# A change to a kernel

A Trainium2 kernel in raw Bass. Each change is traced through the code before it is run; then its result is given, and at the end why.

## The inputs

From the reference program:

~~~python
kernel_name = 'mk_gnn_preln_d4_gnn_r16_9e0f8b'
~~~

The reference program's inputs, by name, type and shape:

~~~text
x: float32 [6250, 96]
src: int32 [100000]
dst: int32 [100000]
L0_gnn_qW: float32 [96, 96]
L0_gnn_kW: float32 [96, 96]
L0_gnn_vW: float32 [96, 96]
L1_gnn_W: float32 [96, 96]
L1_gnn_b: float32 [96]
L3_gnn_W1: float32 [96, 96]
L3_gnn_b1: float32 [96]
L3_gnn_W2: float32 [96, 96]
L3_gnn_b2: float32 [96]
~~~

## The kernel

This version passes the check below. Parts that the changes do not touch are left out, as marked.

~~~python
from contextlib import ExitStack
import concourse.bass as bass
from concourse import mybir
ALU = mybir.AluOpType
ACT = mybir.ActivationFunctionType
AX = mybir.AxisListType
F32, F16, BF16, F8 = mybir.dt.float32, mybir.dt.float16, mybir.dt.bfloat16, mybir.dt.float8e4
I32, U16, U8 = mybir.dt.int32, mybir.dt.uint16, mybir.dt.uint8
P = 128
NODES, EDGES, D, HEADS = 6250, 100000, 96, 4
DH = D // HEADS
TILES = -(-NODES // P)
LAST = NODES - (TILES - 1) * P
GROUP = 2 * P
GROUPS = -(-NODES // GROUP)
WIDE = GROUPS * GROUP
PAIRS = (TILES + 1) // 2
BTILES = 2 * PAIRS
RUN = 36
# ... lines 20 to 25 left out
CHUNK = 5
CHUNKS = GROUPS // CHUNK
CP = 2 * CHUNKS
# ... lines 29 to 32 left out
BANK = 4
UP = -(-GROUPS // BANK)
HOMES = 5
# ... lines 36 to 38 left out
SLOT = RING * BANK * GROUP
# ... lines 40 to 50 left out
class Sig:
    def __init__(self, k, name, start=0):
        self.sem = k.top.enter_context(k.nc.semaphore(name))
        self.base = start
        if start:
            k.pe.sem_inc(self.sem, start)
        k.sigs.append(self)
    def at(self, n):
        return self.base + n
class Beat(Sig):
    def __init__(self, k, name, per, primed=True):
        super().__init__(k, name, per if primed else 0)
        self.per = per
    def at(self, X, e):
        return X * self.per + (e + 1 + self.base)
class Kernel:
    def __init__(self, nc, top):
        self.nc, self.top, self.sigs = nc, top, []
        self.v, self.a, self.pe, self.pool, self.sp = nc.vector, nc.scalar, nc.tensor, nc.gpsimd, nc.sync
    def sig(self, name, start=0):
        return Sig(self, name, start)
    def buf(self, ctx, name, shape, dt):
        return ctx.enter_context(self.nc.sbuf_tensor(name, shape, dt))
    def bank(self, ctx, name, dt=F32):
        return ctx.enter_context(self.nc.psum_tensor(name, [P, 2048 // mybir.dt.size(dt)], dt))
    def settle(self, eng):
        eng.sem_inc(self.spare.sem, 1)
# ... lines 78 to 81 left out
def flat(ap):
    return ap.rearrange("p a d -> p (a d)")
def tiles_of(b):
    return slice(b * RING, (b + 1) * RING)
def signals(k):
    k.spare = k.sig("spare")
    k.const_raw, k.consts, k.ident_b = k.sig("const_raw"), k.sig("consts"), k.sig("ident_b")
    k.x_zero, k.dall_in, k.x_in, k.params_in = (k.sig(x) for x in ("x_zero", "dall_in", "x_in", "params_in"))
    k.below, k.first_ps, k.first, k.edges_in = (k.sig(x) for x in ("below", "first_ps", "first", "edges_in"))
    k.ln_x, k.ln_sum, k.ln_mean, k.ln_cen, k.ln_sq, k.ln_var, k.ln_vare, k.ln_std, k.ln_rstd, k.ln_h = (
        k.sig(x) for x in ("ln_x", "ln_sum", "ln_mean", "ln_cen", "ln_sq", "ln_var", "ln_vare", "ln_std", "ln_rstd",
                           "ln_h"))
    k.lin_tr, k.lin_copied, k.lin_mm, k.lin_out = (k.sig(x) for x in ("lin_tr", "lin_copied", "lin_mm", "lin_out"))
    k.x_plus, k.q_unit, k.q_unit_ps, k.q_root, k.q_scaled, k.q_per, k.q_hi, k.q_lo = (
        k.sig(x) for x in ("x_plus", "q_unit", "q_unit_ps", "q_root", "q_scaled", "q_per", "q_hi", "q_lo"))
    k.bound_in = k.sig("bound_in")
    k.rows_t, k.rows_sb, k.kv_zero = (k.sig(x) for x in ("rows_t", "rows_sb", "kv_zero"))
    k.rows_out = [k.sig(f"rows_out{h}") for h in range(2)]
    k.prepared = k.sig("prepared")
    k.bt, k.val, k.counted, k.before, k.same, k.prod, k.ranked, k.rank, k.hot_r, k.placed, k.slots_out = (
        k.sig(x) for x in ("bt", "val", "counted", "before", "same", "prod", "ranked", "rank", "hot_r", "placed",
                           "slots_out"))
    k.codes, k.decoded, k.planes = k.sig("codes"), k.sig("decoded"), k.sig("planes")
    k.base1, k.full_s, k.full_ps, k.filled_s = (k.sig(x) for x in ("base1", "full_s", "full_ps", "filled_s"))
    attention_signals(k)
    k.most_s, k.most_ps, k.verdict = (k.sig(x) for x in ("most_s", "most_ps", "verdict"))
def constants_and_loads(k, x_in, dst_in, ws):
    v, a, pool, sp = k.v, k.a, k.pool, k.sp
# ... lines 110 to 127 left out
    def sync():
        sp.dma_start(k.dall[:], dst_in.rearrange("(p e) -> p e", p=SCAN)).then_inc(k.dall_in.sem, 16)
# ... lines 130 to 141 left out
def load_edges(k, src_in, dst_in):
    v, a, pe, pool, sp = k.v, k.a, k.pe, k.pool, k.sp
    with ExitStack() as ctx:
# ... lines 145 to 148 left out
        first = k.buf(ctx, "first", [1, GROUPS], I32)
        pc = k.bank(ctx, "pc")
# ... lines 151 to 153 left out
        def gpsimd():
            pool.iota(bound[:], [[GROUP, GROUPS]], base=0, channel_multiplier=0,
                      allow_small_or_imprecise_dtypes=True).then_inc(k.bound_in.sem, 1)
# ... lines 157 to 160 left out
        def vector():
            v.wait_ge(k.dall_in.sem, k.dall_in.at(16))
            v.wait_ge(k.bound_in.sem, k.bound_in.at(1))
# ... lines 164 to 167 left out
            v.wait_ge(k.first_ps.sem, k.first_ps.at(1))
            v.tensor_scalar(first_f[:], pc[0:1, 0:GROUPS], float(STRIDE), float(EDGES - CAP + STRIDE), ALU.mult,
                            ALU.min).then_inc(k.first.sem, 1)
            v.wait_ge(k.first.sem, k.first.at(1))
            v.tensor_scalar(first[:], first_f[:], -float(STRIDE), 0.0, ALU.add, ALU.max).then_inc(k.first.sem, 1)
# ... lines 173 to 180 left out
        def tensor():
            pe.wait_ge(k.consts.sem, k.consts.at(1))
            pe.wait_ge(k.below.sem, k.below.at(2))
            pe.matmul(pc[0:1, 0:GROUPS], k.ones[0:SCAN, 0:1], below[:], start=True, stop=True).then_inc(k.first_ps.sem, 1)
# ... lines 185 to 187 left out
        def scalar():
            a.wait_ge(k.first.sem, k.first.at(2))
# ... lines 190 to 198 left out
        def sync():
            sp.wait_ge(k.first.sem, k.first.at(2))
# ... lines 201 to 207 left out
class Norm:
    def __init__(self, k):
        self.k = k
        self.mean, self.var, self.rstd = k.col
# ... lines 212 to 261 left out
class Linear:
    def __init__(self, k, ctx, name, src, w, cols, bias, finish):
        self.k, self.src, self.w, self.cols, self.finish = k, src, w, cols, finish
        self.rows_in = D + 1 if bias else D
        self.tr = [k.bank(ctx, f"{name}_tr{i}") for i in range(2)]
        self.mm = [k.bank(ctx, f"{name}_mm{i}") for i in range(4)]
# ... lines 268 to 275 left out
    def copies(self, i):
# ... lines 277 to 279 left out
        for h, (j0, j1) in enumerate(((0, 4), (4, RING))):
            a.wait_ge(k.lin_tr.sem, k.lin_tr.at(2 * i + h + 1))
            a.activation(k.aT[i % 2][0:D, j0 * P:j1 * P], self.tr[h][0:D, 0:(j1 - j0) * P],
                         ACT.Copy).then_inc(k.lin_copied.sem, 1)
# ... lines 284 to 327 left out
class Folded:
    PARTS = ((0, 4), (4, RING))
    def __init__(self, k, bank, src, w, ready, eng, finish):
        self.k, self.bank, self.src, self.w, self.ready, self.eng, self.finish = k, bank, src, w, ready, eng, finish
# ... lines 332 to 345 left out
    def copy(self, b, h):
# ... lines 347 to 351 left out
        a.activation(k.aT[h][0:D, 0:(j1 - j0) * P], self.bank[0:D, 0:(j1 - j0) * P], ACT.Copy).then_inc(k.lin_copied.sem, 1)
# ... lines 353 to 360 left out
    def output(self, b, h):
# ... lines 362 to 364 left out
        self.finish(slice(RING * b + j0, RING * b + j1),
                    self.bank[:, 0:(j1 - j0) * D].rearrange("p (t d) -> p t d", d=D)).then_inc(k.lin_out.sem, 1)
# ... lines 367 to 373 left out
class Projection:
    PAIR = 2
    def __init__(self, k, ctx):
        self.k = k
        k.q2 = k.H[:].bitcast(F16)
        self.w2 = k.buf(ctx, "wq_squares", [D, 3 * D], F32)
        self.w = k.buf(ctx, "wq_scaled", [D, 3 * D], F32)
        self.unit = k.buf(ctx, "q_unitb", [P, 3], F32)
        self.per_unit = k.buf(ctx, "q_per_unit", [P, 3], F32)
        self.turned = k.bank(ctx, "q_turned")
        self.out = ctx.enter_context(k.nc.psum_tensor("q_out", [P, self.PAIR, 512], F32))
    def squares(self):
# ... lines 386 to 388 left out
        pe.matmul(self.turned[:, 0:3 * D], k.ones[0:D, :], self.w2[:], start=True, stop=True).then_inc(k.q_unit_ps.sem, 1)
    def roots(self):
        k, v, a, unit = self.k, self.k.v, self.k.a, self.unit
        v.wait_ge(k.q_unit_ps.sem, k.q_unit_ps.at(1))
# ... lines 393 to 397 left out
        a.sqrt(unit[:], unit[:]).then_inc(k.q_root.sem, 1)
    def units(self):
        k, v, a, pe, pool = self.k, self.k.v, self.k.a, self.k.pe, self.k.pool
        unit, per_unit = self.unit, self.per_unit
        v.wait_ge(k.q_root.sem, k.q_root.at(1))
        v.tensor_scalar(unit[:].bitcast(I32), unit[:].bitcast(I32), EXPONENT, None, ALU.bitwise_and).then_inc(k.q_unit.sem, 1)
        v.wait_ge(k.q_unit.sem, k.q_unit.at(4))
        v.tensor_scalar(unit[:], unit[:], 1.0 / TOP, None, ALU.mult).then_inc(k.q_unit.sem, 1)
        v.wait_ge(k.q_unit.sem, k.q_unit.at(5))
        v.reciprocal(per_unit[:], unit[:]).then_inc(k.q_per.sem, 1)
        v.tensor_tensor(k.score_unit[:], unit[:, 0:1], unit[:, 1:2], ALU.mult).then_inc(k.q_per.sem, 1)
        v.tensor_copy(k.v_unit[:], unit[:, 2:3])
        v.wait_ge(k.q_per.sem, k.q_per.at(2))
        v.reciprocal(k.bound[:, 0:1], k.score_unit[:]).then_inc(k.q_per.sem, 1)
        for w in range(3):
            t = v.tensor_scalar(self.w[:, w * D:(w + 1) * D], k.wq[:, w * D:(w + 1) * D], per_unit[0:D, w:w + 1], None,
                                ALU.mult)
        t.then_inc(k.q_scaled.sem, 1)
        v.wait_ge(k.q_per.sem, k.q_per.at(3))
        v.tensor_scalar(k.bound[:, 1:2], k.bound[:, 0:1], -CLIP, None, ALU.mult).then_inc(k.q_per.sem, 1)
        v.wait_ge(k.q_per.sem, k.q_per.at(4))
        v.tensor_scalar(k.bound[:, 0:1], k.bound[:, 0:1], CLIP, None, ALU.mult).then_inc(k.q_per.sem, 1)
        pool.memset(k.kv[:, TILES:BTILES, :, :], 0.0).then_inc(k.kv_zero.sem, 1)
        pe.wait_ge(k.q_scaled.sem, k.q_scaled.at(1))
        a.wait_ge(k.x_plus.sem, k.x_plus.at(BODIES))
# ... lines 423 to 431 left out
    def copy(self, g):
# ... lines 433 to 436 left out
        a.activation(k.aT[g % 2][0:D, 0:n * P], self.turned[0:D, 0:n * P], ACT.Copy).then_inc(k.lin_copied.sem, 1)
# ... lines 438 to 453 left out
        for of, hi, _ in self.places(g):
# ... lines 455 to 470 left out
def bucket_edges(k, projection):
    v, a, pe, pool, sp = k.v, k.a, k.pe, k.pool, k.sp
    with ExitStack() as ctx:
        ti = k.buf(ctx, "ti", [P, GROUPS, RUN], I32)
        base = k.buf(ctx, "base", [P, GROUPS], F32)
# ... lines 476 to 487 left out
        before = [k.buf(ctx, f"before{i}", [P, TILES, 2], BF16) for i in range(2)]
# ... lines 489 to 502 left out
        pt = [projection.turned[:].bitcast(F16)] + [projection.out[:, i, :].bitcast(F16) for i in range(2)]
        pc = k.bank(ctx, "pc2")
# ... lines 505 to 513 left out
        def moved(t, g):
            row = t[:, g, 0:RUN]
            return bass.AP(row.tensor, row.offset, [row.ap[0], [2, TWOS_RUN], [1, RUN]])
        def vector():
# ... lines 518 to 522 left out
            v.wait_ge(k.base1.sem, k.base1.at(2))
# ... lines 524 to 528 left out
            v.tensor_scalar(valid[:], rel[:], float(GROUP - 1), None, ALU.is_le).then_inc(k.prepared.sem, 1)
# ... lines 530 to 575 left out
            v.tensor_reduce(k.filled[:], pc[0:1, 0:2], AX.X, ALU.add).then_inc(k.filled_s.sem, 1)
# ... lines 577 to 611 left out
        def gpsimd():
            pool.iota(base[:], [[GROUP, GROUPS]], base=0, channel_multiplier=0,
                      allow_small_or_imprecise_dtypes=True).then_inc(k.base1.sem, 1)
            pool.memset(tile0[:], 0.0).then_inc(k.base1.sem, 1)
        def tensor():
# ... lines 617 to 626 left out
            for n, (h, i, x) in enumerate((h, i, x) for h, (x0, x1) in enumerate(x_halves) for i in range(2)
# ... lines 628 to 632 left out
                pe.transpose(pt[n // 8 % 3][0:2 * GROUPS, (n % 8) * P:(n % 8 + 1) * P],
                             flat(rows16[:, i, 2 * x:2 * x + 2, :]), identh[:]).then_inc(k.rows_t.sem, 1)
            pe.wait_ge(k.full_s.sem, k.full_s.at(2))
            pe.matmul(pc[0:1, 0:2], k.ones[:, 0:1], k.full[:], start=True, stop=True).then_inc(k.full_ps.sem, 1)
# ... lines 637 to 643 left out
        def tensor_rank(g):
            parts = [same[g % 2][:, j, :].rearrange("p (a t) -> p a t", t=2) for j in range(RUN)]
            parts += [prod[:, :, j, :] for j in range(EVEN, TILES)] + [prod2[:, :, j, :] for j in range(EVEN // 2)]
            to = pr[:, 0:RUN].rearrange("p (a t) -> p a t", t=2)
# ... lines 648 to 664 left out
        def scalar():
            for turn in range(GROUPS + 1):
                g = turn - 1
                if turn:
# ... lines 669 to 671 left out
                    a.activation(rank[:], pr[:, 0:RUN], ACT.Copy).then_inc(k.rank.sem, 1)
                if turn < GROUPS:
# ... lines 674 to 676 left out
                    a.activation(before[turn % 2][:], over(pp[turn % 2][:, 0:TILES], 2), ACT.Copy).then_inc(k.before.sem, 1)
                    projection.copy(turn)
                if turn:
                    a.wait_ge(k.placed.sem, k.placed.at(g + 1))
                    a.activation(placed[:, 0:TILES, g:g + 1], po[:, 0:TILES].unsqueeze(2), ACT.Copy).then_inc(k.slots_out.sem, 1)
                if turn < GROUPS:
                    projection.high(turn)
            for n0 in range(0, 2 * PAIRS, 8):
                n1 = min(n0 + 8, 2 * PAIRS)
                a.wait_ge(k.rows_t.sem, k.rows_t.at(n1))
                a.activation(flat(k.slot_rows[:, n0:n1, :]), pt[n0 // 8 % 3][0:2 * GROUPS, 0:(n1 - n0) * P],
                             ACT.Copy).then_inc(k.rows_sb.sem, 1)
# ... lines 689 to 691 left out
        def spread(eng, h, i):
# ... lines 693 to 695 left out
            to = k.rows_d.rearrange("(x t) i (g e) -> t i g x e", t=2, e=P)
            for odd in range(2):
                eng.dma_start(to[odd, i][:, x0:x1, :], k.slot_rows[odd * GROUPS:(odd + 1) * GROUPS, n0:n0 + x1 - x0, :]
# ... lines 699 to 709 left out
def attention_signals(k):
    k.rows_in = [Beat(k, f"at_rows{i}", 32, primed=False) for i in range(HOMES)]
    k.turned, k.hot, k.hot_d = (Beat(k, f"at_{x}", CP) for x in ("turned", "hot", "hot_d"))
    k.built = Beat(k, "at_built", 2 * GROUPS)
    k.queried, k.scored, k.summed_qk, k.clipped, k.exped = (
        Beat(k, f"at_{x}", CP) for x in ("queried", "scored", "summed_qk", "clipped", "exped"))
    k.taken, k.kv_out = Beat(k, "at_taken", 3 * CP), Beat(k, "at_kv_out", 3 * CP)
    k.slots_s, k.high_d, k.parts_d = (Beat(k, f"at_{x}", n) for x, n in (("slots_s", 2), ("high_d", 2), ("parts_d", 4)))
# ... lines 718 to 725 stand in the diff
    rows = [k.buf(ctx, f"rows{i}", [P, 2, CHUNK * P], F16) for i in range(HOMES)]
    ss = [k.buf(ctx, f"ss{i}", [P, 4, CHUNKS, 2 * TWOS], BF16) for i in range(2)]
    high_d = [k.buf(ctx, f"high_d{i}", [P, CHUNKS * TWOS, HIGH_D, 2], BF16) for i in range(2)]
    low_d = [k.buf(ctx, f"low_d{i}", [P, CHUNKS * TWOS, LOW_D, 2], BF16) for i in range(2)]
    highs, lows = k.buf(ctx, "highs", [P, HIGH_D, 2], BF16), k.buf(ctx, "lows", [P, LOW_D, 2], BF16)
    q2 = [k.buf(ctx, f"q2_{i}", [P, 2, D], F16) for i in range(2)]
# ... lines 732 to 739 left out
    sums = [k.buf(ctx, f"sums{i}", [P, AV], F32) for i in range(2)]
    row = [k.buf(ctx, f"row_{i}", [P, GROUPS, P], U16) for i in range(2)]
    col = [k.buf(ctx, f"col_{i}", [P, GROUPS, P], U16) for i in range(2)]
    rowsum = k.buf(ctx, "rowsum", [P, TILES * UP], F32)
    bits = k.buf(ctx, "bits", [P, TILES * UP], I32)
    most = k.buf(ctx, "most", [P, 2], F32)
# ... lines 746 to 752 stand in the diff
    def lagged(X, c, lag, first, chunks):
        e = c - lag
        if e < 0:
            return () if first else ((X - 1, e + CP),)
        return ((X, e),) if e < chunks else ()
    def units(e):
        g1 = (e % CHUNKS + 1) * CHUNK
        return [(g // BANK + UP * (e // CHUNKS), g - g % BANK, g % BANK + 1)
                for g in range(g1 - CHUNK, g1) if g % BANK == BANK - 1 or g == GROUPS - 1]
    def load_rows(X, e):
        b, i, at = e // CHUNKS, e % HOMES, (e % CHUNKS) * CHUNK * P
        sp.wait_ge(k.turned.sem, k.turned.at(X, e - HOMES))
# ... lines 765 to 785 stand in the diff
            v.wait_ge(k.kv_out.sem, k.kv_out.at(X, 3 * e + n))
        v.wait_ge(k.queried.sem, k.queried.at(X, e))
        v.wait_ge(k.summed_qk.sem, k.summed_qk.at(X, e - 2))
        v.tensor_tensor(qk[i][:].rearrange("p (g d) -> p g d", d=D), pq[:, 0:CHUNK * D].rearrange("p (g d) -> p g d", d=D),
                        kv[i][:, :, 0:D], ALU.mult).then_inc(k.scored.sem, 1)
    def score_sum(X, e):
        i = e % 2
# ... lines 793 to 806 left out
    def factors(X, e):
        b = e // CHUNKS
# ... lines 809 to 814 left out
        high = [P, CHUNKS * TWOS, HIGH_D, 2]
        low = [P, CHUNKS * TWOS, LOW_D, 2]
# ... lines 817 to 822 left out
    def one_hots(X, e):
        b, h, i, c = e // CHUNKS, e % HOMES, e % 2, e % CHUNKS
# ... lines 825 to 827 left out
        v.wait_ge(k.built.sem, k.built.at(X, CHUNK * (e - 1) - 1))
# ... lines 829 to 836 left out
    def vector_step(X, c, first=False, chunks=CP):
        for x, e in lagged(X, c, 2, first, chunks):
            score(x, e)
        for x, e in lagged(X, c, 0, first, chunks):
# ... lines 841 to 868 left out
    def normalize(X, b):
# ... lines 870 to 873 left out
        k.settle(pool)
# ... lines 875 to 878 left out
    def gpsimd_step(X, c, first=False, chunks=CP):
        for x, e in lagged(X, c, 2, first, chunks):
            clip(x, e)
            weigh(x, e)
        for x, e in lagged(X, c, 4, first, chunks):
            if e % CHUNKS == CHUNKS - 1:
                denominate(x, e // CHUNKS)
        for x, e in lagged(X, c, LAG, first, chunks):
            if e % CHUNKS == CHUNKS - 1:
                normalize(x, e // CHUNKS)
    def take(X, e, of):
        i = e % 2
        pe.wait_ge(k.turned.sem, k.turned.at(X, e))
        g0 = (e % CHUNKS) * CHUNK
        for g in of:
# ... lines 894 to 896 left out
            for m in range(2):
                for part in range(2):
                    t = pe.matmul(pk[(3 * e + n) % 2][:, place:place + 2 * D], hT[i][:, 1 + m, g * P:(g + 1) * P],
                                  k.kv[:, 2 * (g0 + g) + m, part, :], start=m == part == 0, stop=m == part == 1)
            if g % 2 == 1 or g == CHUNK - 1:
                t.then_inc(k.taken.sem, 1)
    def query(X, e):
        b, i = e // CHUNKS, e % 2
        pe.wait_ge(k.scored.sem, k.scored.at(X, e - 1))
        if e % CHUNKS == 0:
            pe.wait_ge(k.q_in.sem, k.q_in.at(X, b))
        for g in range(CHUNK):
            for part in range(2):
                t = pe.matmul(pq[:, g * D:(g + 1) * D], hT[i][:, 0, g * P:(g + 1) * P], q2[b][:, part, :],
                              start=part == 0, stop=part == 1)
        t.then_inc(k.queried.sem, 1)
    def total(X, e):
        b, i, g0 = e // CHUNKS, e % 2, (e % CHUNKS) * CHUNK
        pe.wait_ge(k.weighted.sem, k.weighted.at(X, e))
        if g0 == 0:
            pe.wait_ge(k.totalled.sem, k.totalled.at(X, b - 1))
        for g in range(CHUNK):
            t = pe.matmul(pr[:, 0:AV], hs[e % HOMES][:, g, :], wv[i][:, g, :],
                          start=g0 + g == 0, stop=g0 + g == GROUPS - 1)
        t.then_inc(k.summed.sem, 1)
    def build(X, e):
        i, b, g0 = e % 2, e // CHUNKS, (e % CHUNKS) * CHUNK
        pe.wait_ge(k.hot.sem, k.hot.at(X, e))
        pe.wait_ge(k.hot_d.sem, k.hot_d.at(X, e))
        one = hs[e % HOMES][:].rearrange("p g e -> p (g e)").bitcast(BF16).rearrange("p (g e h) -> p g e h", e=P, h=2)
        for g in range(CHUNK):
# ... lines 928 to 937 stand in the diff
            take(x, e, range(4))
            query(x, e)
            take(x, e, range(4, CHUNK))
# ... lines 941 to 961 stand in the diff
        a.wait_ge(k.summed.sem, k.summed.at(X, e - 2))
        a.activation(wv[i][:, :, D:D + HEADS], sc[i][:].rearrange("p (g h) -> p g h", h=HEADS), ACT.Exp,
                     scale=k.score_unit[:]).then_inc(k.exped.sem, 1)
    def copy_q(X, b):
        a.wait_ge(k.queried.sem, k.queried.at(X, CHUNKS * (b + 1) - 1 - CP))
        a.activation(flat(q2[b][:]), k.q2[:, 2 * X + b, :], ACT.Copy).then_inc(k.q_in.sem, 1)
    def copy_kv(X, e):
# ... lines 969 to 971 left out
        for n in range(3):
            count = min(2, CHUNK - 2 * n)
            a.wait_ge(k.taken.sem, k.taken.at(X, 3 * e + n))
            a.activation(flat(kv[i][:, 2 * n:2 * n + count, :]), pk[(3 * e + n) % 2][:, 0:count * 2 * D],
                         ACT.Copy).then_inc(k.kv_out.sem, 1)
    def copy_sums(X, e):
        b = e // CHUNKS
        a.wait_ge(k.summed.sem, k.summed.at(X, e))
        a.wait_ge(k.normed.sem, k.normed.at(X, b - 2))
        a.activation(sums[b][:], pr[:, 0:AV], ACT.Copy).then_inc(k.totalled.sem, 1)
    def scalar_step(X, c, first=False, chunks=CP):
        for x, e in lagged(X, c, 1, first, chunks):
            copy_kv(x, e)
# ... lines 985 to 996 stand in the diff
    def paired(eng, step):
        for c in range(LAG):
            step(0, c, first=True)
        with eng.Fori(0, PAIRS - 1) as X:
            for c in range(LAG, CP):
                step(X, c)
            for c in range(LAG):
                step(X + 1, c)
        for c in range(LAG, last_chunks + LAG + 1):
            step(PAIRS - 1, c, chunks=last_chunks)
    def vector():
# ... lines 1008 to 1016 left out
        v.wait_ge(k.out_c.sem, k.out_c.at(PAIRS - 1, last_tiles * UP - 1))
        v.tensor_copy(bits[:], rowsum[:]).then_inc(k.most_s.sem, 1)
        v.wait_ge(k.normed.sem, k.normed.at(PAIRS - 1, last_tiles - 1))
        v.tensor_reduce(most[:, 1:2], k.odeg[:, 0:TILES], AX.X, ALU.max).then_inc(k.most_s.sem, 1)
        v.wait_ge(k.most_s.sem, k.most_s.at(2))
        v.tensor_scalar(bits[:], bits[:], NIBBLES, None, ALU.bitwise_and)
        v.tensor_scalar(most[:, 1:2], most[:, 1:2], FULLEST, None, ALU.is_gt).then_inc(k.most_s.sem, 1)
        v.wait_ge(k.most_s.sem, k.most_s.at(3))
        v.tensor_reduce(most[:, 0:1], bits[:], AX.X, ALU.max).then_inc(k.most_s.sem, 1)
        v.wait_ge(k.most_s.sem, k.most_s.at(4))
        v.tensor_tensor(k.most[:], most[:, 0:1], most[:, 1:2], ALU.max).then_inc(k.most_s.sem, 1)
# ... lines 1028 to 1036 stand in the diff
    with ExitStack() as ctx:
        pf = k.bank(ctx, "pf")
        high = k.buf(ctx, "highest", [1, 1], F32)
        fits = k.fits
        pe.matmul(pf[0:1, 0:P], k.most[:], k.ident[:], start=True, stop=True).then_inc(k.most_ps.sem, 1)
        v.wait_ge(k.most_ps.sem, k.most_ps.at(1))
        v.tensor_reduce(high[:], pf[0:1, 0:P], AX.X, ALU.max).then_inc(k.verdict.sem, 1)
# ... lines 1044 to 1052 left out
def dense_signals(k):
    k.ring_in = [k.sig(f"ring{r}") for r in range(RING)]
    k.used, k.free, k.done = k.sig("used", RING - 1), k.sig("free", RING), k.sig("done", RING)
    k.u_set, k.exps, k.prods, k.hi, k.res, k.lo, k.hi2, k.res2, k.lo2 = (
        k.sig(x) for x in ("u_set", "exps", "prods", "hi", "res", "lo", "hi2", "res2", "lo2"))
    k.low, k.sums, k.den_ok, k.inv, k.msg = (k.sig(x) for x in ("low", "sums", "den_ok", "inv", "msg"))
    k.agg = k.sig("agg", 1)
    k.deg0, k.deg_sqrt, k.deg_rec, k.deg_end = (k.sig(x) for x in ("deg0", "deg_sqrt", "deg_rec", "deg_end"))
    k.begun, k.part = k.sig("begun"), k.sig("part")
    k.z_sum, k.uf, k.u_hi, k.u_res, k.u_ready = (k.sig(x) for x in ("z_sum", "uf", "u_hi", "u_res", "u_ready"))
    k.ended, k.scaled = k.sig("ended"), k.sig("scaled")
    k.high_s, k.high_t, k.unit, k.unit_ps, k.per_unit = (
        k.sig(x) for x in ("high_s", "high_t", "unit", "unit_ps", "per_unit"))
    k.x_out = k.sig("x_out")
def edge_signals(k):
    k.e_all, k.e_in, k.e_ix, k.e_row = (k.sig(x) for x in ("e_all", "e_in", "e_ix", "e_row"))
    k.e_rel, k.e_hot = k.sig("e_rel", 1), k.sig("e_hot", 1)
    k.e_sum, k.e_acc = k.sig("e_sum", 1), k.sig("e_acc", 1)
    k.e_qk, k.e_score, k.e_clip, k.e_exp, k.e_pub, k.e_rows, k.e_zero = (
        k.sig(x) for x in ("e_qk", "e_score", "e_clip", "e_exp", "e_pub", "e_rows", "e_zero"))
class Blocks:
    def __init__(self, k, ps, U, cols):
        self.k, self.ps, self.U, self.cols = k, ps, U, cols
    def loads(self, p, odd):
        k, sp, i = self.k, self.k.sp, 2 * p + odd
        for r in range(RING):
            if r == RING - 1:
                sp.wait_ge(k.done.sem, k.done.at(RING * i))
            else:
                sp.wait_ge(k.used.sem, k.used.at((RING - 1) * i + r + 1 - (RING - 1)))
            g0 = RING * p + (BANK - 1) * odd
            src = k.c_d[r * RING:(r + 1) * RING, :, g0 * GROUP:(g0 + BANK) * GROUP]
# ... lines 1085 to 1107 left out
        k, sp = self.k, self.k.sp
# ... lines 1109 to 1124 left out
def softmax_dense(k, ps, bank, Y, Ua):
    v, a, pe = k.v, k.a, k.pe
    with ExitStack() as ctx:
# ... lines 1128 to 1202 left out
        def scalar():
            for turn in range(BODIES + 4):
                if turn >= 4:
# ... lines 1206 to 1209 left out
                    a.activation(U[:, t, 3 * D:4 * D], Y[:, t, :], ACT.Copy, scale=LO).then_inc(k.lo2.sem, 1)
                if 3 <= turn < BODIES + 3:
                    b, t = turn - 3, tiles_of(turn - 3)
                    a.wait_ge(k.prods.sem, k.prods.at(b + 1))
                    a.activation(U[:, t, 2 * D:3 * D], Y[:, t, :], ACT.Copy).then_inc(k.hi2.sem, 1)
                if 2 <= turn < BODIES + 2:
# ... lines 1216 to 1219 left out
                    a.activation(U[:, t, 0:D], k.T[:, t, :], ACT.Copy).then_inc(k.hi.sem, 1)
# ... lines 1221 to 1224 left out
        def scalar_sums():
            for i in range(BODIES):
                for j in range(RING):
                    a.wait_ge(k.free.sem, k.free.at(RING * i + j + 1 - RING))
                    a.wait_ge(k.done.sem, k.done.at(RING * i + j + 1))
                    a.activation(lo[:, j, :, :], halves(ps[j])[:, :, 1, :], ACT.Copy, scale=1.0 / LO).then_inc(k.low.sem, 1)
# ... lines 1231 to 1238 left out
                a.activation(Ua[:, tiles, 0:D], k.T[:, tiles, :], ACT.Copy).then_inc(k.hi.sem, 1)
                a.wait_ge(k.res.sem, k.res.at(i + 1))
                a.activation(Ua[:, tiles, D:2 * D], k.T[:, tiles, :], ACT.Copy, scale=LO).then_inc(k.u_ready.sem, RING)
# ... lines 1242 to 1283 left out
def begin(k, b):
# ... lines 1285 to 1288 left out
    v.tensor_scalar(k.H[:, t, :], k.T[:, t, :], ALPHA, None, ALU.mult).then_inc(k.part.sem, 1)
def appnp_dense(k, Ua):
    v, a, pe, sp = k.v, k.a, k.pe, k.sp
    with ExitStack() as ctx:
# ... lines 1293 to 1300 left out
        def loads(n):
            for r in range(RING):
                sp.wait_ge(k.done.sem, k.done.at(RING * n["at"] + r + 1 - RING))
                k.settle(sp)
                sp.dma_start(k.ring[:, r, 0:WIDE], k.t_d[RING * n["body"] + r, :, :]).then_inc(k.ring_in[r].sem, 16)
        def products(n, U):
            for r in range(RING):
                pe.wait_ge(k.free.sem, k.free.at(RING * n["at"] + r + 1 - RING))
                pe.wait_ge(k.ring_in[r].sem, k.ring_in[r].at(16 * n["at"] + 16))
# ... lines 1310 to 1317 left out
        def rows(n):
            for j in range(RING):
# ... lines 1320 to 1329 left out
                v.tensor_tensor(res[j][:], uf[j][:], flat(n["next"][:, tile, 0:D]), ALU.subtract).then_inc(k.u_res.sem, 1)
        def copies(n):
            for j in range(RING):
# ... lines 1333 to 1336 left out
                a.activation(lo[j][:], ps[j][:, D:2 * D], ACT.Copy, scale=1.0 / LO).then_inc(k.low.sem, 1)
                a.wait_ge(k.uf.sem, k.uf.at(of))
                k.settle(a)
                a.activation(flat(n["next"][:, tile, 0:D]), uf[j][:], ACT.Copy).then_inc(k.u_hi.sem, 1)
# ... lines 1341 to 1343 left out
                a.activation(flat(n["next"][:, tile, D:2 * D]), res[j][:], ACT.Copy, scale=LO).then_inc(k.u_ready.sem, 1)
# ... lines 1345 to 1368 left out
def gcn_sums(k, blocks, ps, lo, z, UD, scale, unit, folded, vector_end, scalar_end, ended=None):
# ... lines 1370 to 1385 left out
    def scalar():
        for i in range(BODIES):
            for j in range(RING):
                a.wait_ge(k.free.sem, k.free.at(RING * i + j + 1 - RING))
                a.wait_ge(k.done.sem, k.done.at(RING * i + j + 1))
                a.activation(lo[:, j, :], ps[j][:, D:2 * D], ACT.Copy, scale=1.0 / LO).then_inc(k.low.sem, 1)
# ... lines 1392 to 1409 left out
def gcn_dense(k, ps, bank, U, UD2, high):
    v, a = k.v, k.a
    with ExitStack() as ctx:
# ... lines 1413 to 1433 left out
        def scalar():
            for turn in range(BODIES + 3):
                if turn >= 3:
                    b, t = turn - 3, tiles_of(turn - 3)
                    a.wait_ge(k.res.sem, k.res.at(b + 1))
                    a.activation(U[:, t, D:2 * D], k.T[:, t, :], ACT.Copy, scale=LO).then_inc(k.lo.sem, 1)
                if 2 <= turn < BODIES + 2:
                    b, t = turn - 2, tiles_of(turn - 2)
                    a.wait_ge(k.scaled.sem, k.scaled.at(b + 1))
                    a.activation(U[:, t, 0:D], UD[:, t, :], ACT.Copy).then_inc(k.hi.sem, 1)
# ... lines 1444 to 1465 left out
def gcn_second_dense(k, ps, bank, U, UD, highs, out):
    v, a, pe, sp = k.v, k.a, k.pe, k.sp
    with ExitStack() as ctx:
# ... lines 1469 to 1502 left out
        def scalar():
            for turn in range(BODIES + 1):
                if turn < BODIES:
                    t = tiles_of(turn)
                    a.wait_ge(k.scaled.sem, k.scaled.at(turn + 1))
                    a.activation(U[:, t, 0:D], k.T[:, t, :], ACT.Copy).then_inc(k.hi.sem, 1)
                if turn:
                    b, t = turn - 1, tiles_of(turn - 1)
                    a.wait_ge(k.res.sem, k.res.at(b + 1))
                    a.activation(U[:, t, D:2 * D], k.T[:, t, :], ACT.Copy, scale=LO).then_inc(k.lo.sem, 1)
# ... lines 1513 to 1522 left out
        def store(b):
            n = RING - 1 if b == BODIES - 1 else RING
            sp.wait_ge(k.lin_out.sem, k.lin_out.at(2 * b + 2))
            sp.dma_start(out[RING * b * P:(RING * b + n) * P, :].rearrange("(k p) f -> p k f", p=P),
                         k.X[:, RING * b:RING * b + n, :]).then_inc(k.x_out.sem, 16)
            if n < RING:
                sp.dma_start(out[NODES - LAST:NODES, :], k.X[0:LAST, TILES - 1, :]).then_inc(k.x_out.sem, 16)
# ... lines 1530 to 1532 left out
    sp = k.sp
# ... lines 1534 to 1554 left out
class Edges:
    def __init__(self, k, ctx, src_in, dst_in):
        self.k = k
        self.src = k.buf(ctx, "e_src", [SCAN, COLS], I32)
        self.dst = k.buf(ctx, "e_dst", [SCAN, COLS], I32)
        self.ix = k.buf(ctx, "e_ixb", [SCAN, 2], I32)
        self.rel = k.buf(ctx, "e_relb", [SCAN, 1], F32)
        self.hot = k.buf(ctx, "e_hotb", [SCAN, P], F32)
        self.count0 = k.buf(ctx, "e_count0", [SCAN, P], F32)
        self.row = k.buf(ctx, "e_rowb", [SCAN, 3 * D], F32)
        self.kv = k.buf(ctx, "e_kv", [SCAN, 3 * D], F32)
        self.msg = k.buf(ctx, "e_msg", [SCAN, 2 * D + 1], F32)
        self.sc = k.buf(ctx, "e_sc", [SCAN, HEADS], F32)
        self.acc = k.buf(ctx, "e_accb", [P, TILES, 2 * D + 1], F32)
        self.wide = k.buf(ctx, "e_wide", [P, TILES, 2 * D + 1], F32)
        self.ps = k.bank(ctx, "e_ps")
        self.m_d = k.nc.dram_tensor("e_pairs", [TILES * P, 2 * D + 1], F32).ap()
        self.u_d = k.nc.dram_tensor("e_rows_d", [TILES * P, D], F32).ap()
        k.sp.dma_start(self.src[:], src_in.rearrange("(p e) -> p e", p=SCAN)).then_inc(k.e_in.sem, 16)
        k.sp.dma_start(self.dst[:], dst_in.rearrange("(p e) -> p e", p=SCAN)).then_inc(k.e_in.sem, 16)
        k.v.tensor_scalar(self.count0[:], k.count1[0:SCAN, 0:P], 1.0, None, ALU.subtract).then_inc(k.e_zero.sem, 1)
        for e in (k.v, k.pool):
            e.wait_ge(k.e_in.sem, k.e_in.at(32))
            e.wait_ge(k.e_zero.sem, k.e_zero.at(1))
        k.e_in.base += 32
        k.e_zero.base += 1
    def publish(self, table, rows):
# ... lines 1582 to 1584 left out
        k.sp.wait_ge(k.e_rows.sem, k.e_rows.at(0))
        k.sp.dma_start(table.rearrange("(k p) f -> p k f", p=P), rows).then_inc(k.e_pub.sem, 16)
        for e in (k.v, k.a, k.pool):
            e.wait_ge(k.e_pub.sem, k.e_pub.at(0))
    def sum(self, loads, key, width, attend=False):
# ... lines 1590 to 1592 left out
        def gpsimd():
            pool.wait_ge(k.e_zero.sem, k.e_zero.at(1))
# ... lines 1595 to 1603 left out
        def attention(e):
            q, key_rows, val = self.row[:, 0:D], self.kv[:, D:2 * D], self.kv[:, 2 * D:3 * D]
            v.tensor_tensor(self.msg[:, 0:D], q, key_rows, ALU.mult).then_inc(k.e_qk.sem, 1)
            v.wait_ge(k.e_qk.sem, k.e_qk.at(e + 1))
            v.tensor_reduce(self.sc[:], self.msg[:, 0:D].rearrange("p (h d) -> p h d", d=DH), AX.X,
                            ALU.add).then_inc(k.e_score.sem, 1)
            v.wait_ge(k.e_score.sem, k.e_score.at(e + 1))
            v.tensor_scalar(self.sc[:], self.sc[:], 10.0, -10.0, ALU.min, ALU.max).then_inc(k.e_clip.sem, 1)
            v.memset(self.msg[:, D + HEADS:AV], 1.0)
            v.wait_ge(k.e_exp.sem, k.e_exp.at(e + 1))
            v.tensor_tensor(self.msg[:, 0:D].rearrange("p (h d) -> p h d", d=DH),
                            val.rearrange("p (h d) -> p h d", d=DH), over(self.msg[:, D:D + HEADS], DH), ALU.mult)
        def vector():
            v.memset(self.acc[:, :, 0:width], 0.0).then_inc(k.e_zero.sem, 1)
            v.wait_ge(k.e_zero.sem, k.e_zero.at(1))
            with v.Fori(0, COLS) as e:
# ... lines 1620 to 1627 left out
                with v.Fori(0, TILES) as b:
# ... lines 1629 to 1637 left out
                    part = flat(self.acc[:, bass.ds(b, 1), 0:width])
                    v.tensor_tensor(part, part, self.ps[:, 0:width], ALU.add).then_inc(k.e_acc.sem, 1)
        def scalar():
            with a.Fori(0, COLS) as e:
                a.wait_ge(k.e_clip.sem, k.e_clip.at(e + 1))
                a.activation(self.msg[:, D:D + HEADS], self.sc[:], ACT.Exp).then_inc(k.e_exp.sem, 1)
# ... lines 1644 to 1663 left out
def general_layers(k, x_in, src_in, dst_in, out):
    v, a, sp = k.v, k.a, k.sp
# ... lines 1666 to 1685 left out
    with ExitStack() as ctx:
        E = Edges(k, ctx, src_in, dst_in)
        wide = E.wide
        def step(ins, n=1):
            ins.then_inc(k.e_rows.sem, n)
            k.e_rows.base += n
            v.wait_ge(k.e_rows.sem, k.e_rows.at(0))
# ... lines 1693 to 1707 left out
        v.memset(wide[:, :, 2 * D:2 * D + 1], 1.0).then_inc(k.e_rows.sem, 1)
# ... lines 1709 to 1719 left out
        for x in (k.pe, a):
            x.wait_ge(k.e_rows.sem, k.e_rows.at(0))
# ... lines 1722 to 1728 left out
        v.wait_ge(k.part.sem, k.part.at(0))
        v.sem_inc(k.e_rows.sem, 1)
        for s in range(STEPS):
# ... lines 1732 to 1734 left out
            v.tensor_tensor(k.T, k.T, k.H[:], ALU.add).then_inc(k.e_rows.sem, 1)
        k.e_rows.base += 1
        v.wait_ge(k.e_rows.sem, k.e_rows.at(0))
# ... lines 1738 to 1743 left out
        for name, w, eng, finish in (("e_l3a", k.wl[1], a, relu_to_h), ("e_l3b", k.wl[2], v, relu_add_to_x)):
            v.tensor_tensor(k.T, k.H[:], over(k.dinv[:], D), ALU.mult).then_inc(k.e_rows.sem, 1)
# ... lines 1746 to 1749 left out
            for x in (k.pe, a):
                x.wait_ge(k.e_rows.sem, k.e_rows.at(0))
            linear(k, name, k.T, w, D, True, eng, finish(k))
    store_x(k, out)
def gnn(nc, x_in, src_in, dst_in, qw, kw, vw, w1, b1, w31, b31, w32, b32, out):
    with ExitStack() as top:
# ... lines 1756 to 1759 left out
        v, a, pe, pool, sp = k.v, k.a, k.pe, k.pool, k.sp
        k.rows_d = nc.dram_tensor("slot_rows_d", [BTILES, 2, GROUPS * P], F16).ap()
        k.c_d = nc.dram_tensor("adjacency", [BTILES, P, WIDE], U8).ap()
        k.t_d = nc.dram_tensor("adjacency_t", [BTILES, P, WIDE], U8).ap()
        k.X = k.buf(top, "X", [P, TILES, D], F32)
# ... lines 1765 to 1780 left out
        k.col = [k.buf(top, f"col{i}", [P, TILES], F32) for i in range(3)]
# ... lines 1782 to 1805 left out
        before = [s.base for s in k.sigs]
        with nc.If(dense > 0):
            dense_layers(k, out)
        for s, base in zip(k.sigs, before):
# ... lines 1810 to 1815 left out
def kernel(**inputs):
# ... lines 1817 to 1821 left out
    for name in _INS:
        arr = np.ascontiguousarray(inputs[name])
        arrays[f"in_{name}_dram"] = arr
        args.append(nc.dram_tensor(f"in_{name}_dram", arr.shape, mybir.dt.from_np(arr.dtype), kind="ExternalInput").ap())
    for i, (shape, dtype) in enumerate(_OUTS):
        args.append(nc.dram_tensor(f"out_{i}_dram", shape, mybir.dt.from_np(np.dtype(dtype)), kind="ExternalOutput").ap())
# ... lines 1828 to 1830 left out
~~~

## The check

Each version is built for the chip and then run in the instruction-level simulator with its race detector on. The run must end, and the outputs must be finite and agree with the reference within bounds. A version can fail by a data race, a semaphore race, a deadlock, NaN or inf, wrong values, a read of memory that it has not written, or a refusal by the build. The simulator fills memory that was never written with NaN and refuses most reads of bytes that still belong to an earlier tile. The race detector takes semaphore waits and drains, with what follows from them, as order. Queue order serves between TensorE's matmuls and transposes, except in the row-tile case below; on another engine it does not order a compute instruction's write after an earlier compute instruction's read, whatever the distance. It also counts as data races, when nothing orders them, two engines on one PSUM bank and 32-partition quadrant, reads included; two matmuls from different row tiles of one tiling mode into one bank and quadrant; and two Pool instructions in which different Q7 cores both read or both write the same 16 partitions, the cores being counted from each operand's start partition. A wait on an engine's compute instruction covers its earlier compute instructions. Most reads of SBUF or PSUM bytes last written under another tensor's name are refused, padding included.

## Change 1, to the kernel above

~~~diff
--- before.py
+++ after.py
@@ -718,8 +718,9 @@
     k.weighted, k.summed = Beat(k, "at_weighted", CP), Beat(k, "at_summed", CP)
     k.q_in, k.denom, k.inverse, k.normed = (Beat(k, f"at_{x}", 2) for x in ("q_in", "denom", "inverse", "normed"))
     k.ratio, k.totalled = (Beat(k, f"at_{x}", 2) for x in ("ratio", "totalled"))
-    k.row_out = [Beat(k, f"at_row{b}", 32) for b in range(2)]
-    k.out_c, k.out_t = (Beat(k, f"at_{x}", 2 * UP) for x in ("out_c", "out_t"))
+    k.row_out, k.col_in, k.col_out = ([Beat(k, f"at_{x}{b}", 16 * CHUNKS) for b in range(2)]
+                                      for x in ("row_out", "col_in", "col_out"))
+    k.out_c = Beat(k, "at_out_c", 2 * UP)
     k.av_set = k.sig("av_set")
 def attention_and_adjacency(k, ctx):
     v, a, pe, pool, sp = k.v, k.a, k.pe, k.pool, k.sp
@@ -746,7 +747,6 @@
     pq, pr = k.bank(ctx, "pq"), k.bank(ctx, "pr")
     pk = [k.bank(ctx, f"pk{i}") for i in range(2)]
     pc = [k.bank(ctx, f"pc_{i}") for i in range(2)]
-    pt = [k.bank(ctx, f"pt_{i}") for i in range(2)]
     LAG = 5
     last_tiles = TILES - 2 * (PAIRS - 1)
     last_chunks = last_tiles * CHUNKS
@@ -765,21 +765,34 @@
         k.settle(sp)
         src = k.rows_d[2 * X + b, :, at:at + CHUNK * P]
         sp.dma_start(rows[i][:], src.partition_broadcast(P)).then_inc(k.rows_in[i].sem, 16)
-    def store(X, b):
-        sp.wait_ge(k.out_c.sem, k.out_c.at(X, UP * (b + 1) - 1))
+    def parts(e):
+        u = units(e)
+        return e // CHUNKS, u[0][1], u[-1][1] + u[-1][2], u[-1][0]
+    def send(X, e):
+        b, g0, g1, u = parts(e)
+        c = e % CHUNKS
+        sp.wait_ge(k.out_c.sem, k.out_c.at(X, u))
         k.settle(sp)
-        sp.dma_start(k.c_d[2 * X + b, :, :], flat(row[b][:]).bitcast(U8)).then_inc(k.row_out[b].sem, 16)
-        sp.wait_ge(k.out_t.sem, k.out_t.at(X, UP * (b + 1) - 1))
+        sp.dma_start(k.c_d[2 * X + b, :, g0 * GROUP:g1 * GROUP],
+                     flat(row[b][:, g0:g1, :]).bitcast(U8)).then_inc(k.row_out[b].sem, 16)
+        sp.wait_ge(k.col_out[b].sem, k.col_out[b].at(X, 16 * c + 15 - 16 * CHUNKS))
         k.settle(sp)
-        sp.dma_start(k.t_d[2 * X + b, :, :], flat(col[b][:]).bitcast(U8)).then_inc(k.row_out[b].sem, 16)
+        sp.dma_start_transpose(col[b][:, g0:g1, :], flat(row[b][:, g0:g1, :])).then_inc(k.col_in[b].sem, 16)
+    def send_transposed(X, e):
+        b, g0, g1, _ = parts(e)
+        sp.wait_ge(k.col_in[b].sem, k.col_in[b].at(X, 16 * (e % CHUNKS) + 15))
+        k.settle(sp)
+        sp.dma_start(k.t_d[2 * X + b, :, g0 * GROUP:g1 * GROUP],
+                     flat(col[b][:, g0:g1, :]).bitcast(U8)).then_inc(k.col_out[b].sem, 16)
     def sync_step(X, c, first=False, chunks=CP):
         if first and c == LAG - 1:
             sp.wait_ge(k.rows_out[1].sem, k.rows_out[1].at(64))
         for x, e in lagged(X, c, 0, first, chunks):
             load_rows(x, e)
         for x, e in lagged(X, c, 3, first, chunks):
-            if e % CHUNKS == CHUNKS - 1:
-                store(x, e // CHUNKS)
+            send(x, e)
+        for x, e in lagged(X, c, 5, first, chunks):
+            send_transposed(x, e)
     def score(X, e):
         i = e % 2
         for n in range(3):
@@ -928,10 +941,8 @@
             u, part = (g0 + g) // BANK + UP * b, (g0 + g) % BANK
             if part == 0:
                 pe.wait_ge(k.out_c.sem, k.out_c.at(X, u - 2))
-                pe.wait_ge(k.out_t.sem, k.out_t.at(X, u - 2))
             to = hd[i][:, g // 2, :, :, g % 2].rearrange("p a b -> p (a b)")
-            pe.matmul(pc[u % 2][:, part * P:(part + 1) * P], one[:, g, :, 1], to, start=True, stop=True)
-            pe.matmul(pt[u % 2][:, part * P:(part + 1) * P], to, one[:, g, :, 1], start=True,
+            pe.matmul(pc[u % 2][:, part * P:(part + 1) * P], one[:, g, :, 1], to, start=True,
                       stop=True).then_inc(k.built.sem, 1)
     def tensor_step(X, c, first=False, chunks=CP):
         for x, e in lagged(X, c, 1, first, chunks):
@@ -941,21 +952,16 @@
             build(x, e)
         for x, e in lagged(X, c, 3, first, chunks):
             total(x, e)
-    def evacuate_c(X, e):
+    def evacuate(X, e):
         b = e // CHUNKS
+        if e % CHUNKS == 0:
+            a.wait_ge(k.row_out[b].sem, k.row_out[b].at(X, -1))
+            a.wait_ge(k.col_in[b].sem, k.col_in[b].at(X, -1))
         for u, g, count in units(e):
+            a.wait_ge(k.built.sem, k.built.at(X, GROUPS * b + g + count - 1))
             k.settle(a)
             a.activation(flat(row[b][:, g:g + count, :]), pc[u % 2][:, 0:count * P], ACT.Copy,
                          accum_out=rowsum[:, bass.ds(X * (2 * UP) + u, 1)]).then_inc(k.out_c.sem, 1)
-    def evacuate_t(X, e):
-        b = e // CHUNKS
-        if e % CHUNKS == 0:
-            a.wait_ge(k.row_out[b].sem, k.row_out[b].at(X, -1))
-        for u, g, count in units(e):
-            a.wait_ge(k.built.sem, k.built.at(X, GROUPS * b + g + count - 1))
-            k.settle(a)
-            a.activation(flat(col[b][:, g:g + count, :]), pt[u % 2][:, 0:count * P],
-                         ACT.Copy).then_inc(k.out_t.sem, 1)
     def exponent(X, e):
         i = e % 2
         a.wait_ge(k.clipped.sem, k.clipped.at(X, e))
@@ -985,12 +991,10 @@
         for x, e in lagged(X, c, 4, first, chunks):
             if e % CHUNKS == CHUNKS - 1:
                 copy_sums(x, e)
-        for x, e in lagged(X, c, 1, first, chunks):
-            evacuate_t(x, e)
         for x, e in lagged(X, c, 2, first, chunks):
             exponent(x, e)
         for x, e in lagged(X, c, 1, first, chunks):
-            evacuate_c(x, e)
+            evacuate(x, e)
         for x, e in lagged(X, c, 0, first, chunks):
             if e % CHUNKS == 0:
                 copy_q(x, e // CHUNKS)
@@ -1028,9 +1032,9 @@
     vector(), paired(pool, gpsimd_step), paired(pe, tensor_step), paired(a, scalar_step), paired(sp, sync_step)
     for e in (v, a, pe, pool, sp):
         for b in range(2):
-            e.wait_ge(k.row_out[b].sem, k.row_out[b].at(PAIRS - 1 if b < last_tiles else PAIRS - 2, 31))
+            for s in (k.row_out[b], k.col_out[b]):
+                e.wait_ge(s.sem, s.at(PAIRS - 1 if b < last_tiles else PAIRS - 2, 16 * CHUNKS - 1))
         e.wait_ge(k.normed.sem, k.normed.at(PAIRS - 1, last_tiles - 1))
-        e.wait_ge(k.out_t.sem, k.out_t.at(PAIRS - 1, last_tiles * UP - 1))
         e.wait_ge(k.most_s.sem, k.most_s.at(5))
 def verdict(k):
     v, pe = k.v, k.pe
~~~

### Trace

1. Hunks in order.
 - Signals: `row_out`, `col_in`, `col_out` become pairs of Beats with per = 16*CHUNKS; `out_t` goes.
 - Banks: `pt` goes.
 - Sync: `store` is replaced by `parts`, `send`, `send_transposed`; `col[b]` is now filled by a DMA transpose of `row[b]`. Lags are 3 and 5.
 - `build`: the transposed matmul and the `out_t` wait go; `built` moves to the `pc` matmul.
 - Scalar: `evacuate_c` and `evacuate_t` merge into `evacuate`.
 - `scalar_step`: the earlier evacuation call goes.
 - End waits: `row_out` and `col_out` replace `row_out` and `out_t`.

2. Constants. GROUPS = ceil(6250/256) = 25, CHUNKS = 5, CP = 10, TILES = 49, PAIRS = 25, UP = 7, last_tiles = 1, last_chunks = 5. A new Beat has per 80 and starts at 80, so `at(X, n)` = 80X + n + 81. `units` gives these ranges for e = 0..4: groups 0:4, 4:8, 8:12, 12:20, 20:25, with last u = 0, 1, 2, 4, 6. The ranges tile 0:25 with no gap, so `c_d` and `t_d` are covered over all 6400 bytes.

3. Is the content of `col` the same? Before, `pt` held `to`ᵀ·`one` per group, exactly the transpose of `pc` = `one`ᵀ·`to`. The DMA turns each 128x128 U16 block of `row` if the builder maps [P, n*128] to [P, n, 128] blockwise. The element is 2 bytes, the partitions are 128, the destination is SBUF and the issuer is SP, which meets the Trainium skill's DMA transpose constraints (2-byte dtype, multiple of 16 partitions, HWDGE). Block starts are multiples of 256 bytes within the row. The builder's shape handling is not printed, so no refusal can be argued from it.

4. Does `build` still guard the banks? It waits `out_c.at(X, u - 2)` before part 0, and `pc[u % 2]` is read only by `evacuate`. For chunk 3, u = 4 needs u = 2, evacuated with chunk 2. For chunk 4, u = 6 needs u = 4, from chunk 3. The `built` increment stays one per group, on the last matmul of that group, so `evacuate` at `built.at(X, GROUPS * b + g + count - 1)` covers the unit. The removed `out_t` wait protected `pt` alone.

5. Can the reordered scalar queue block? `exponent` for chunk c-1 now precedes the `built` wait for chunk c. Its `clipped` wait hangs on vector and pool work fed by `queried` and `kv_out`. On PE, the printed `query` call stands before the build of that step, and `copy_kv` is first on scalar. The `summed` wait in `exponent` is two chunks back. No cycle appears in the printed lines.

6. Writing `row[b]` again. At e % 5 == 0 scalar waits `row_out[b].at(X, -1)` = 80X + 80 and the same value on `col_in[b]`. For X = 1 that is 160: the primer 80 plus all five DMAs of 16. The next sends on that b need `out_c` from this very evacuation, so nothing later can contribute. Only full completion reaches 160. Both readers of `row[b]` are covered.

7. Ends. The final sync steps run c = 5..10 with chunks = 5: `send_transposed` reaches e = 4 at c = 9. The tail waits `col_out[0].at(24, 79)` = 2080 = 80 + 25*80, and `col_out[1].at(23, 79)` = 2000 = 80 + 24*80. Both are exact totals. `row_out` is likewise, and no hang comes from the counts.

8. Now the wait between the transpose and its store: `sp.wait_ge(k.col_in[b].sem, k.col_in[b].at(X, 16 * (e % CHUNKS) + 15))`. Which transposes may be in flight when it is tested?
 - Step 3: `send(0, 0)` issues transpose 0 on `col_in[0]`.
 - Step 4: `send(0, 1)` issues transpose 1 on the same semaphore.
 - Step 5: `send(0, 2)` issues transpose 2, then `send_transposed(0, 0)` waits for 80 + 16 = 96.
 Total increments that may arrive before this wait are 48, while the wait asks for 16. Does an earlier wait on SP force transpose 0 to have landed? `load_rows` waits `turned`, `send` waits `out_c` for compute, and `col_out[b].at(0, 16c + 15 - 80)` asks 16, 32, 48, below the primer 80, so it is met at once. None depends on `col_in`. Scalar's `col_in[0]` wait for X = 0 asks 80, also already met.

9. Does queue order on SP help? The Trainium skill's DMA page says completion is not FIFO per issuing engine, that a DMA runs on up to 16 SDMA engines that finish independently, and that two DMAs in flight on one semaphore can fill each other's count, hence its advice of one semaphore per in-flight slot. Thus 96 may be reached by, say, 15 increments of transpose 0 and one of transpose 1. The store to `t_d` of `col[0][:, 0:4, :]` could then read bytes not yet written. `settle(sp)` only increments `spare` and orders nothing here. A middle trip, e = 2 at step 7, asks 128 after transposes 3 and 4 were issued: the same fault. For e = 4 on b = 0, asking 160, no further transpose exists yet, so that one is exact.

10. The reuse wait `col_out[b].at(X, 16 * c + 15 - 16 * CHUNKS)` has the same shape. For X = 1, b = 0, c = 0 it asks 96, while all five stores of X = 0 have been issued. It comes later than step 9. By contrast `rows_in` keeps one semaphore per home, and the old `row_out` was waited only at its full total.

11. Is a crossbar conflict present? All transposes are issued from SP, a single stream, so the two-stream corruption does not apply. PSUM shrinks by two banks, so space eases.

12. Weighing. The fault met first is the `col_in[0]` wait in `send_transposed(0, 0)`: three transposes share one semaphore and a partial count is waited for. It exists on every schedule because nothing printed separates the transposes. It is a wait that different increments can meet, with the unordered read of `col` as its consequence. A semaphore race is the forecast; a data race on `col` is the nearest alternative, and a refusal of the transpose operands is less likely.

Verdict before the run: it fails with a semaphore race (chance of passing: 10 in 100).

### Result

The version failed with a semaphore race.

~~~text
SemaphoreRace: SP (I-7929) waits for semaphore $188 at_col_in0 >= 96, which can be met by SP (I-7877) (incremented it to 96) and also by SP (I-7925) (incremented it to 128): on hardware the wait may pass after either.
~~~

## Trying a fix

Steps 8 and 9 found it: at_col_in0 >= 96 is met by I-7877, the first transpose, or by I-7925, a later one reaching 128. Each transpose must land before the next is issued. Step 10's col_out wait has the same shape and is given the full total.

~~~diff
--- before.py
+++ after.py
@@ -776,5 +776,6 @@
         sp.dma_start(k.c_d[2 * X + b, :, g0 * GROUP:g1 * GROUP],
                      flat(row[b][:, g0:g1, :]).bitcast(U8)).then_inc(k.row_out[b].sem, 16)
-        sp.wait_ge(k.col_out[b].sem, k.col_out[b].at(X, 16 * c + 15 - 16 * CHUNKS))
+        if c == 0:
+            sp.wait_ge(k.col_out[b].sem, k.col_out[b].at(X, -1))
         k.settle(sp)
         sp.dma_start_transpose(col[b][:, g0:g1, :], flat(row[b][:, g0:g1, :])).then_inc(k.col_in[b].sem, 16)
@@ -790,8 +791,8 @@
         for x, e in lagged(X, c, 0, first, chunks):
             load_rows(x, e)
+        for x, e in lagged(X, c, 4, first, chunks):
+            send_transposed(x, e)
         for x, e in lagged(X, c, 3, first, chunks):
             send(x, e)
-        for x, e in lagged(X, c, 5, first, chunks):
-            send_transposed(x, e)
     def score(X, e):
         i = e % 2
~~~

With lag 4 placed before lag 3, SP waits for transpose e before it issues transpose e + 1, so each `col_in` wait counts everything issued so far. At c == 0 all five stores of the previous X on that b are issued and none later, so `col_out` at(X, -1) is exact. No semaphore is added and the final totals stay. The main remaining risk is that the transpose's block layout gives wrong values, which the first fault could have hidden. Chance of passing: 82 in 100.

The patched version passed the check.

The run confirms the patched version in the simulator; it was not run on a chip. The patch cures the fault but orders more than needed: "Each transpose must land before the next is issued" is false, since a semaphore per in-flight transpose would serve too. For the same reason the `col_out` wait does not strictly need the full total: a semaphore per block would serve there. Overlap between transposes is given up, and at c == 0 SP waits for all five earlier stores. The `col_out` hunk was not tested alone, so it is not proven.

## Why change 1 failed

The deciding rule is on the Trainium skill's DMA page: SDMA engines finish independently, so two DMAs in flight on one semaphore can pass a partial wait before the first has landed. Before the change, `col` was filled by scalar under `out_t`, and `row_out` was waited for only at its full total. On a chip, stale `col` bytes could be stored to `t_d`; not run here.

The trace in hindsight. The forecast was right. Steps 8 and 9 decided it, and both hold. The doubt in step 3 about the transpose operands is settled for the build and, by the patched version's pass, for the values checked; step 5 rested partly on left-out lines. Step 10's `col_out` reuse wait asks 96 at X = 1, c = 0 after five stores were issued. No run reports a fault there. The patched version asks 160 there, the full total of those stores and the primer.

To carry over. When a change puts several DMAs in flight on one semaphore, compare each wait with everything that may be issued on it before the wait passes: a partial total proves nothing about the first DMA unless the others start only after it has landed, so give each in-flight slot its own semaphore, wait for the full total, or wait for each DMA before issuing the next.
